# A change to a kernel

A Trainium2 kernel in Tile for eight cores. Each change is traced through the code before it is run; then its result is given, and at the end why.

## The inputs

From the reference program:

~~~python
kernel_name = 'mk_decoder_postln_d1_seqx_r8_268561'
~~~

The reference program's inputs, by name, type and shape, before any split over the cores:

~~~text
x: bfloat16 [16, 128, 256]
ctx_2048: bfloat16 [16, 128, 256]
L0_attn_Wq: bfloat16 [256, 256]
L0_attn_bq: bfloat16 [256]
L0_attn_Wk: bfloat16 [64, 256]
L0_attn_bk: bfloat16 [64]
L0_attn_Wv: bfloat16 [64, 256]
L0_attn_bv: bfloat16 [64]
L0_attn_Wo: bfloat16 [256, 256]
L0_attn_bo: bfloat16 [256]
L0_attn_q_gain: bfloat16 [16]
L0_xattn_time_decay: bfloat16 [256]
L0_xattn_time_first: bfloat16 [256]
L0_ffn_up_weight: bfloat16 [1024, 256]
L0_ffn_down_weight: bfloat16 [256, 1024]
L0_ffn_up_scale: bfloat16 [1024]
L0_ffn_down_scale: bfloat16 [256]
L0_ffn_output_scale: bfloat16 [1]
~~~

## The kernel

This version passes the check below. Lines that stand in the diff are not repeated here, as marked.

~~~python
import numpy as np
import ml_dtypes
from concourse import mybir
BF = mybir.dt.bfloat16
F32 = mybir.dt.float32
ALU = mybir.AluOpType
ACTF = mybir.ActivationFunctionType
AX = mybir.AxisListType
BIG = -1.0e30
NEG = -1.0e38
def input_shard_spec():
    s = ("core_a", "core_b", "hbm")
    return {"x": (s, None, None), "ctx_2048": (s, None, None)}
def _consts():
    bf = ml_dtypes.bfloat16
    p = np.arange(128)
    inv = 1.0 / 10000.0 ** (np.arange(0, 16, 2, dtype=np.float32) / 16)
    fr = np.outer(p.astype(np.float32), inv).astype(np.float32)
    cos, sin = np.cos(fr), np.sin(fr)
    rope = np.zeros((128, 2, 20, 16), np.float32)
    rope[:, 0, :, :8] = cos[:, None]
    rope[:, 0, :, 8:] = cos[:, None]
    rope[:, 1, :, :8] = sin[:, None]
# ... lines 24 to 56 stand in the diff
        xt = cp.tile([128, 2, 256], BF, name="xt")
        ct = cp.tile([128, 2, 256], BF, name="ct")
        wq = cp.tile([128, 2, 256], BF, name="wq")
        wkv = cp.tile([128, 256], BF, name="wkv")
        wo = cp.tile([128, 2, 256], BF, name="wo")
# ... lines 62 to 137 stand in the diff
            V.scalar_tensor_tensor(out=rr[:, b, 0:16], in0=rr[:, b, 0:16], scalar=0.25, in1=gain[:],
                                   op0=ALU.mult, op1=ALU.mult)
        for b in range(2):
            t1 = wk.tile([128, 20, 16], BF, name="t1")
            t2 = wk.tile([128, 20, 16], BF, name="t2")
            V.tensor_mul(out=t1[:], in0=qkb[b][:], in1=rope[:, 0])
            G.tensor_mul(out=t2[:, :, 0:8], in0=qkb[b][:, :, 8:16], in1=rope[:, 1, :, 0:8])
# ... lines 145 to 314 stand in the diff
            xT2 = wk.tile([128, 2, 128], BF, name="xT2")
            V.tensor_copy(out=xT2[:], in_=pt[:])
            hd = wk.tile([128, 8, 128], BF, name="hd")
            for hh in range(2):
                ph = ps.tile([128, 4, 128], F32, tag=("sc", "st")[hh], name="ph")
                for i in range(4):
# ... lines 321 to 345 stand in the diff
~~~

## The check

Each version is built for the chip and then run in the instruction-level simulator with its race detector on. The run must end, and the outputs must be finite and agree with the reference within bounds. A version can fail by a data race, a semaphore race, a deadlock, NaN or inf, wrong values, a read of memory that it has not written, or a refusal by the build. The simulator fills memory that was never written with NaN and refuses most reads of bytes that still belong to an earlier tile. Tile gives a tile its slot at its first write; tiles of one tag take their slots in the order in which the code first writes them, while other ready work may be reordered; a deadlock over slots is found when the kernel is built.

## Change 1, to the kernel above

~~~diff
--- before.py
+++ after.py
@@ -24,33 +24,33 @@
     rope[:, 1, :, 8:] = -sin[:, None]
     ident = np.eye(128, dtype=np.float32)
     r = np.arange(64)
-    q = np.arange(128)
-    qa = (q[None] == r[:, None]).astype(np.float32)
-    qb = (q[None] == 64 + r[:, None]).astype(np.float32)
-    qb[63] = (q < 64)
-    ka = np.where(q[None] > r[:, None], BIG, 0.0)
-    kb = np.where(q[None] > 64 + r[:, None], BIG, 0.0)
-    kb[63] = BIG
-    tail = np.zeros((64, 2, 8, 128), np.float32)
-    tail[:, 0, :4] = qa[:, None]
-    tail[:, 1, :4] = qb[:, None]
-    tail[:, 0, 4:] = ka[:, None]
-    tail[:, 1, 4:] = kb[:, None]
-    sel = np.zeros((4, 4, 128), np.float32)
-    for g in range(4):
-        sel[g, g] = 1.0
+    tail = np.zeros((128, 1088), np.float32)
+    for blk in range(8):
+        if blk < 4:
+            c = ((p[:, None] % 64) == r[None]).astype(np.float32)
+        else:
+            c = np.where((p[:, None] % 64) > r[None], BIG, 0.0)
+        tail[:, blk * 128 + 64:blk * 128 + 128] = c
+    sel = np.zeros((128, 12, 128), np.float32)
+    for pp in range(2):
+        for gp in range(2):
+            sel[pp * 4 + 2 * gp, pp * 2 + gp, 0:64] = 1.0
+            sel[pp * 4 + 2 * gp + 1, pp * 2 + gp, 64:128] = 1.0
+        for g in range(4):
+            sel[pp * 4 + g, 4 + pp * 4 + g, :] = 1.0
     return {
+        "ident": ident.astype(bf),
         "rope": rope.reshape(128, 640).astype(bf),
-        "ident": ident.astype(bf),
-        "tail": tail.reshape(64, 2048).astype(bf),
-        "sel": sel.reshape(4, 512).astype(bf),
+        "tail": tail.astype(bf),
+        "sel": sel.reshape(128, 1536).astype(bf),
     }
 def kernel(tc, ins, outs):
     nc = tc.nc
     out = outs[0]
-    x, ctx = ins["x"], ins["ctx_2048"]
     cst = {k: nc.inline_tensor(v, name="c_" + k) for k, v in _consts().items()}
     V, S, G, T = nc.vector, nc.scalar, nc.gpsimd, nc.tensor
+    ld, la, lg = nc.sync.dma_start, nc.scalar.dma_start, nc.gpsimd.dma_start
+    inp = {k: v[:] for k, v in ins.items()}
     with tc.sbuf_pool(name="cp", bufs=1) as cp, tc.sbuf_pool(name="wk", bufs=2) as wk, \
             tc.psum_pool(name="ps", bufs=2) as ps:
         ident = cp.tile([128, 128], BF, name="ident")
@@ -62,76 +62,89 @@
         up = cp.tile([128, 8, 256], BF, name="up")
         dn = cp.tile([128, 2, 1024], BF, name="dn")
         rope = cp.tile([128, 2, 20, 16], BF, name="rope")
-        sel = cp.tile([4, 4, 128], BF, name="sel")
-        brow = cp.tile([1, 384], BF, name="brow")
-        borow = cp.tile([1, 256], BF, name="borow")
-        rows = cp.tile([12, 128], BF, name="rows")
+        sel = cp.tile([128, 12, 128], BF, name="sel")
+        brow = cp.tile([128, 640], BF, name="brow")
+        rows = cp.tile([4, 128], BF, name="rows")
         gain = cp.tile([128, 16], BF, name="gain")
+        usb = cp.tile([128, 1024], BF, name="usb")
         dsb = cp.tile([128, 256], BF, name="dsb")
         osb = cp.tile([128, 1], BF, name="osb")
-        qk = [[cp.tile([128, 8, 128], BF, name=f"qk{b}{h}") for h in range(2)] for b in range(2)]
-        nc.sync.dma_start(out=ident[:], in_=cst["ident"][:])
-        nc.sync.dma_start(out=xt[:], in_=x[:].rearrange("b p d -> p b d"))
-        nc.scalar.dma_start(out=wq[:], in_=ins["L0_attn_Wq"][:].rearrange("(t p) d -> p t d", p=128))
-        nc.scalar.dma_start(out=wkv[0:64, :], in_=ins["L0_attn_Wk"][:, :])
-        nc.scalar.dma_start(out=wkv[64:128, :], in_=ins["L0_attn_Wv"][:, :])
-        nc.sync.dma_start(out=brow[:, 0:256], in_=ins["L0_attn_bq"][:].unsqueeze(0))
-        nc.sync.dma_start(out=brow[:, 256:320], in_=ins["L0_attn_bk"][:].unsqueeze(0))
-        nc.sync.dma_start(out=brow[:, 320:384], in_=ins["L0_attn_bv"][:].unsqueeze(0))
-        nc.sync.dma_start(out=rope[:].rearrange("p a h d -> p (a h d)"), in_=cst["rope"][:])
-        nc.scalar.dma_start(out=gain[:], in_=ins["L0_attn_q_gain"][:].partition_broadcast(128))
-        for b in range(2):
-            for h in range(2):
-                nc.sync.dma_start(out=qk[b][h][64:128].rearrange("p a k -> p (a k)"),
-                                  in_=cst["tail"][:, h * 1024:(h + 1) * 1024])
-        nc.sync.dma_start(out=sel[:].rearrange("p a k -> p (a k)"), in_=cst["sel"][:])
-        nc.sync.dma_start(out=ct[:], in_=ctx[:].rearrange("b p d -> p b d"))
-        nc.sync.dma_start(out=wo[:], in_=ins["L0_attn_Wo"][:].rearrange("(t p) d -> p t d", p=128))
-        nc.sync.dma_start(out=borow[:], in_=ins["L0_attn_bo"][:].unsqueeze(0))
-        nc.sync.dma_start(out=rows[0:2, :], in_=ins["L0_xattn_time_decay"][:].rearrange("(a p) -> a p", p=128))
-        nc.sync.dma_start(out=rows[2:4, :], in_=ins["L0_xattn_time_first"][:].rearrange("(a p) -> a p", p=128))
-        nc.sync.dma_start(out=rows[4:12, :], in_=ins["L0_ffn_up_scale"][:].rearrange("(a p) -> a p", p=128))
-        nc.sync.dma_start(out=up[:], in_=ins["L0_ffn_up_weight"][:].rearrange("(t p) d -> p t d", p=128))
-        nc.sync.dma_start(out=dn[:], in_=ins["L0_ffn_down_weight"][:].rearrange("(t p) d -> p t d", p=128))
-        nc.sync.dma_start(out=dsb[:], in_=ins["L0_ffn_down_scale"][:].partition_broadcast(128))
-        nc.sync.dma_start(out=osb[:], in_=ins["L0_ffn_output_scale"][:].partition_broadcast(128))
-        ones = cp.tile([1, 128], BF, name="ones")
+        tk = [cp.tile([128, 1088], BF, name=f"tk{b}") for b in range(2)]
+        G.memset(brow[:], 0.0)
+        ld(out=xt[:], in_=inp["x"].rearrange("b p d -> p b d"))
+        la(out=wq[:], in_=inp["L0_attn_Wq"].rearrange("(t p) d -> p t d", p=128))
+        ld(out=ident[:], in_=cst["ident"][:])
+        la(out=wkv[0:64, :], in_=inp["L0_attn_Wk"])
+        ld(out=wkv[64:128, :], in_=inp["L0_attn_Wv"])
+        lg(out=brow[0:1, 0:256], in_=inp["L0_attn_bq"].unsqueeze(0))
+        lg(out=brow[0:1, 256:320], in_=inp["L0_attn_bk"].unsqueeze(0))
+        lg(out=brow[0:1, 320:384], in_=inp["L0_attn_bv"].unsqueeze(0))
+        ld(out=rope[:].rearrange("p a h d -> p (a h d)"), in_=cst["rope"][:])
+        ld(out=gain[:], in_=inp["L0_attn_q_gain"].partition_broadcast(128))
+        for b in range(2):
+            ld(out=tk[b][:], in_=cst["tail"][:])
+        ld(out=sel[:].rearrange("p a k -> p (a k)"), in_=cst["sel"][:])
+        ld(out=up[:], in_=inp["L0_ffn_up_weight"].rearrange("(t p) d -> p t d", p=128))
+        lg(out=brow[0:1, 384:640], in_=inp["L0_attn_bo"].unsqueeze(0))
+        ld(out=wo[:], in_=inp["L0_attn_Wo"].rearrange("(t p) d -> p t d", p=128))
+        ld(out=dn[:], in_=inp["L0_ffn_down_weight"].rearrange("(t p) d -> p t d", p=128))
+        ld(out=ct[:], in_=inp["ctx_2048"].rearrange("b p d -> p b d"))
+        ld(out=rows[0:2, :], in_=inp["L0_xattn_time_decay"].rearrange("(a p) -> a p", p=128))
+        ld(out=rows[2:4, :], in_=inp["L0_xattn_time_first"].rearrange("(a p) -> a p", p=128))
+        ld(out=usb[:], in_=inp["L0_ffn_up_scale"].partition_broadcast(128))
+        ld(out=dsb[:], in_=inp["L0_ffn_down_scale"].partition_broadcast(128))
+        ld(out=osb[:], in_=inp["L0_ffn_output_scale"].partition_broadcast(128))
+        ones = cp.tile([128, 128], BF, name="ones")
         V.memset(ones[:], 1.0)
         mhalf = cp.tile([128, 1], F32, name="mhalf")
-        G.memset(mhalf[:], -0.5)
+        V.memset(mhalf[:], -0.5)
         epsq = cp.tile([128, 1], F32, name="epsq")
         V.memset(epsq[:], 1.1920929e-07)
-        tk = [cp.tile([128, 576], BF, name=f"tk{b}") for b in range(2)]
-        for b in range(2):
-            G.memset(tk[b][:], 0.0)
-        xT = [cp.tile([128, 2, 128], BF, name=f"xT{b}") for b in range(2)]
+        nm = [cp.tile([128, 2, 128], BF, name=f"nm{b}") for b in range(2)]
+        ka = [cp.tile([128, 4, 64], BF, name=f"ka{b}") for b in range(2)]
+        kb = [cp.tile([128, 4, 128], BF, name=f"kb{b}") for b in range(2)]
+        va = [cp.tile([128, 2, 2, 17], BF, name=f"va{b}") for b in range(2)]
+        vb = [cp.tile([128, 4, 17], BF, name=f"vb{b}") for b in range(2)]
+        for b in range(2):
+            V.memset(nm[b][:], 0.0)
+            V.memset(kb[b][64:128, :, 0:64], 0.0)
+            V.memset(va[b][:], 0.0)
+            V.memset(va[b][0:64, :, 0, 16:17], 1.0)
+            V.memset(va[b][64:128, :, 1, 16:17], 1.0)
+            V.memset(vb[b][:, :, 16:17], 1.0)
+        xT = [cp.tile([128, 2, 192], BF, name=f"xT{b}") for b in range(2)]
+        wT = cp.tile([128, 2, 384], BF, name="wT")
         for b in range(2):
             pt = ps.tile([128, 2, 128], BF, tag="tp", name="pt")
             for t in range(2):
                 T.transpose(pt[:, t, :], xt[:, b, t * 128:(t + 1) * 128], ident[:])
-            V.tensor_copy(out=xT[b][:], in_=pt[:])
-        wT = cp.tile([128, 2, 384], BF, name="wT")
+            V.tensor_copy(out=xT[b][:, :, 64:192], in_=pt[:])
+            V.tensor_copy(out=xT[b][:, :, 0:64], in_=pt[:, :, 0:64])
         for t in range(2):
-            pt = ps.tile([128, 384], BF, tag="tp", name="pt")
+            pt = ps.tile([128, 384], BF, tag=("sc", "st")[t], name="pt")
             for e in range(2):
                 T.transpose(pt[:, e * 128:(e + 1) * 128], wq[:, e, t * 128:(t + 1) * 128], ident[:])
             T.transpose(pt[:, 256:384], wkv[:, t * 128:(t + 1) * 128], ident[:])
             S.copy(out=wT[:, t, :], in_=pt[:])
-        v1 = [cp.tile([128, 4, 17], BF, name=f"v1{b}") for b in range(2)]
         qkb = [cp.tile([128, 20, 16], BF, name=f"qkb{b}") for b in range(2)]
         rr = cp.tile([128, 2, 20], F32, name="rr")
         ss = cp.tile([128, 2, 20], F32, name="ss")
         for b in range(2):
-            pq = ps.tile([128, 384], F32, tag="acc", name="pq")
-            T.matmul(pq[:], lhsT=xT[b][:, 0, :], rhs=wT[:, 0, :], start=True, stop=False)
-            T.matmul(pq[:], lhsT=xT[b][:, 1, :], rhs=wT[:, 1, :], start=False, stop=False)
-            T.matmul(pq[:], lhsT=ones[:], rhs=brow[:], start=False, stop=True)
+            pq = ps.tile([128, 448], F32, tag="acc", name="pq")
+            T.matmul(pq[:, 0:384], lhsT=xT[b][:, 0, 64:192], rhs=wT[:, 0, :], start=True, stop=False)
+            T.matmul(pq[:, 0:384], lhsT=xT[b][:, 1, 64:192], rhs=wT[:, 1, :], start=False, stop=False)
+            T.matmul(pq[:, 0:384], lhsT=ones[:], rhs=brow[:, 0:384], start=False, stop=False)
+            for t in range(2):
+                T.matmul(pq[:, 384:448], lhsT=xT[b][:, t, 0:128], rhs=wT[:, t, 320:384], start=False, stop=False)
+            T.matmul(pq[:, 384:448], lhsT=ones[:], rhs=brow[:, 320:384], start=False, stop=True)
             sq = wk.tile([128, 320], F32, name="sq")
             S.activation(out=sq[:], in_=pq[:, 0:320], func=ACTF.Square)
             V.tensor_copy(out=qkb[b][:].rearrange("p h d -> p (h d)"), in_=pq[:, 0:320])
-            V.memset(v1[b][:, :, 16:17], 1.0)
-            V.tensor_copy(out=v1[b][:, :, 0:16], in_=pq[:, 320:384].rearrange("p (g d) -> p g d", d=16))
             V.tensor_reduce(out=ss[:, b, :], in_=sq[:].rearrange("p (h d) -> p h d", d=16), axis=AX.X, op=ALU.add)
+            S.copy(out=vb[b][:, :, 0:16], in_=pq[:, 320:384].rearrange("p (g d) -> p g d", d=16))
+            for i in range(2):
+                S.copy(out=va[b][i * 64:(i + 1) * 64, :, i, 0:16],
+                       in_=pq[i * 64:(i + 1) * 64, 384:448].rearrange("p (a i d) -> p a i d", i=2, d=16)[:, :, i, :])
         S.activation(out=rr[:], in_=ss[:], func=ACTF.Sqrt, bias=epsq[:], scale=1.0 / 16)
         V.reciprocal(out=rr[:], in_=rr[:])
         for b in range(2):
@@ -145,170 +158,208 @@
             G.tensor_mul(out=t2[:, :, 8:16], in0=qkb[b][:, :, 0:8], in1=rope[:, 1, :, 8:16])
             V.tensor_add(out=t1[:], in0=t1[:], in1=t2[:])
             V.tensor_mul(
-                out=tk[b][:, 0:256].rearrange("p (j g d) -> p g j d", j=4, g=4),
+                out=tk[b][:, 0:512].rearrange("p (j x) -> p j x", j=4)[:, :, 0:64]
+                    .rearrange("p j (g d) -> p g j d", g=4),
                 in0=t1[:, 0:16, :].rearrange("p (g j) d -> p g j d", g=4),
                 in1=rr[:, b, 0:16].rearrange("p (g j) -> p g j", g=4).unsqueeze(3).to_broadcast([128, 4, 4, 16]))
             V.tensor_mul(
-                out=tk[b][:, 256:576].rearrange("p (g x) -> p g x", x=80)[:, :, 0:16],
+                out=tk[b][:, 512:1088].rearrange("p (g x) -> p g x", x=144)[:, :, 0:16],
                 in0=t1[:, 16:20, :],
                 in1=rr[:, b, 16:20].unsqueeze(2).to_broadcast([128, 4, 16]))
-        for b in range(2):
-            pt = ps.tile([64, 8, 128], BF, tag="tp", name="pt")
+        qT = [cp.tile([128, 2, 4, 64], BF, name=f"qT{b}") for b in range(2)]
+        for b in range(2):
+            pt = ps.tile([128, 8, 128], BF, tag="tp", name="pt")
             for blk in range(8):
-                T.transpose(pt[:, blk, :], tk[b][:, blk * 64:(blk + 1) * 64], ident[:])
-            V.tensor_copy(out=qk[b][0][0:64], in_=pt[:])
-            S.copy(out=qk[b][1][0:64], in_=pt[:])
-        ctT = [cp.tile([128, 2, 128], BF, name=f"ctT{b}") for b in range(2)]
-        for b in range(2):
-            pt = ps.tile([128, 2, 128], BF, tag="tp", name="pt")
-            for t in range(2):
-                T.transpose(pt[:, t, :], ct[:, b, t * 128:(t + 1) * 128], ident[:])
-            S.copy(out=ctT[b][:], in_=pt[:])
-        cols = cp.tile([128, 12], F32, name="cols")
-        pt = ps.tile([128, 12], BF, tag="tp", name="pt")
-        T.transpose(pt[:], rows[:], ident[0:12, 0:12])
-        S.copy(out=cols[:], in_=pt[:])
-        edec = cp.tile([128, 2], F32, name="edec")
-        S.activation(out=edec[:], in_=cols[:, 0:2], func=ACTF.Exp)
-        cc = cp.tile([128, 2], F32, name="cc")
-        V.tensor_sub(out=cc[:], in0=edec[:], in1=cols[:, 2:4])
-        wneg = cp.tile([128, 2, 128], F32, name="wneg")
-        G.memset(wneg[:], 0.0)
-        for t in range(2):
-            G.tensor_scalar(out=wneg[:, t, :], in0=wneg[:, t, :], scalar1=edec[:, t:t + 1], scalar2=-1.0,
-                            op0=ALU.add, op1=ALU.mult)
-            G.memset(wneg[:, t, 127:128], NEG)
-        woT = cp.tile([128, 2, 256], BF, name="woT")
-        for t in range(2):
-            pt = ps.tile([128, 256], BF, tag="tp", name="pt")
-            for e in range(2):
-                T.transpose(pt[:, e * 128:(e + 1) * 128], wo[:, e, t * 128:(t + 1) * 128], ident[:])
-            S.copy(out=woT[:, t, :], in_=pt[:])
+                T.transpose(pt[:, blk, :], tk[b][:, blk * 128:(blk + 1) * 128], ident[:])
+            S.copy(out=qT[b][:].rearrange("p c j q -> p j c q"), in_=pt[:, 0:4, :].rearrange("p j (c q) -> p j c q", c=2))
+            V.tensor_copy(out=ka[b][:], in_=pt[:, 4:8, 0:64])
+            V.tensor_copy(out=kb[b][:, :, 64:128], in_=pt[:, 4:8, 64:128])
+            S.copy(out=kb[b][0:64, :, 0:64], in_=pt[0:64, 4:8, 0:64])
         def layernorm(src, dst):
             st = wk.tile([128, 6], F32, tag="st6", name="st")
             mv = wk.tile([128, 2], F32, tag="mv", name="mv")
-            rs = wk.tile([128, 1], F32, tag="rs", name="rs")
+            rs = wk.tile([128, 2], F32, tag="rs", name="rs")
             V.bn_stats(out=st[:], in_=src)
             V.bn_aggr(out=mv[:], in_=st[:])
-            G.tensor_scalar_add(out=rs[:], in0=mv[:, 1:2], scalar1=1e-5)
-            G.tensor_tensor(out=rs[:], in0=rs[:], in1=mhalf[:], op=ALU.pow)
-            V.tensor_scalar(out=dst, in0=src, scalar1=mv[:, 0:1], scalar2=rs[:], op0=ALU.subtract, op1=ALU.mult)
+            V.tensor_scalar_add(out=rs[:, 0:1], in0=mv[:, 1:2], scalar1=1e-5)
+            G.tensor_tensor(out=rs[:, 0:1], in0=rs[:, 0:1], in1=mhalf[:], op=ALU.pow)
+            G.tensor_scalar(out=rs[:, 1:2], in0=mv[:, 0:1], scalar1=rs[:, 0:1], scalar2=-1.0,
+                            op0=ALU.mult, op1=ALU.mult)
+            S.activation(out=dst, in_=src, func=ACTF.Identity, scale=rs[:, 0:1], bias=rs[:, 1:2])
         x1 = [cp.tile([128, 256], BF, name=f"x1{b}") for b in range(2)]
-        for b in range(2):
-            qa, qb = qk[b]
-            po = ps.tile([128, 4, 4, 17], F32, tag="acc", name="po")
-            for j in range(4):
-                psc = ps.tile([128, 4, 128], F32, tag="sc", name="psc")
-                T.matmul(psc[:, :, 0:64], lhsT=qa[:, j, :], rhs=qa[:, 4:8, 0:64], start=True, stop=True)
-                T.matmul(psc[:, :, 64:128], lhsT=qb[:, j, :], rhs=qb[:, 4:8, 64:128], start=True, stop=True)
-                nm = wk.tile([128, 4], BF, name="nm")
-                V.tensor_reduce(out=nm[:], in_=psc[:], axis=AX.X, op=ALU.max, negate=True)
-                pm = ps.tile([4, 128], BF, tag="tp", name="pm")
-                T.transpose(pm[:], nm[:], ident[:])
-                mt = wk.tile([4, 128], BF, name="mt")
+        woT = cp.tile([128, 2, 256], BF, name="woT")
+        def scores(b):
+            pa_ = ps.tile([128, 2, 4, 64], F32, tag="sc", name="pa_")
+            for p in range(2):
+                T.matmul(pa_[:, p], lhsT=qT[b][:, 0, 2 * p:2 * p + 2, :], rhs=ka[b][:], start=True, stop=True)
+            V.tensor_reduce(out=nm[b][:, 0, 0:8].rearrange("p (a g) -> p a g", a=2), in_=pa_[:], axis=AX.X,
+                            op=ALU.max, negate=True)
+            for p in range(2):
+                pb_ = ps.tile([128, 4, 128], F32, tag="sc", name="pb_")
+                T.matmul(pb_[:], lhsT=qT[b][:, 1, 2 * p:2 * p + 2, :], rhs=kb[b][:], start=True, stop=True)
+                V.tensor_reduce(out=nm[b][:, 1, 4 * p:4 * p + 4], in_=pb_[:], axis=AX.X, op=ALU.max, negate=True)
+        def softmax_av(b):
+            mts = []
+            for h in range(2):
+                pm = ps.tile([128, 128], BF, tag="tp", name="pm")
+                T.transpose(pm[:], nm[b][:, h, :], ident[:])
+                mt = wk.tile([128, 128], BF, tag=f"mt{h}", name="mt")
                 V.tensor_copy(out=mt[:], in_=pm[:])
-                pst = ps.tile([128, 4, 128], F32, tag="st", name="pst")
-                first = True
-                for g in range(4):
-                    T.matmul(pst[:, g, 0:64], lhsT=qa[:, 4 + g, :], rhs=qa[:, j, 0:64], start=first, stop=False)
-                    first = False
-                    T.matmul(pst[:, g, 64:128], lhsT=qb[:, 4 + g, :], rhs=qb[:, j, 64:128], start=False, stop=False)
-                for g in range(4):
-                    T.matmul(pst[:, g, :], lhsT=sel[:, g, :], rhs=mt[:], start=False, stop=(g == 3))
-                pe = wk.tile([128, 4, 128], BF, name="pe")
+                mts.append(mt)
+            po = ps.tile([128, 2, 2, 4, 17], F32, tag="acc", name="po")
+            pst = ps.tile([128, 2, 4, 64], F32, tag="st", name="pst")
+            for gp in range(2):
+                T.matmul(pst[:, gp], lhsT=ka[b][:, 2 * gp:2 * gp + 2, :], rhs=qT[b][:, 0],
+                         start=(gp == 0), stop=False)
+            for gp in range(2):
+                for p in range(2):
+                    T.matmul(pst[:, gp, 2 * p:2 * p + 2, :], lhsT=sel[:, p * 2 + gp, :], rhs=mts[0][:],
+                             start=False, stop=(gp == 1 and p == 1))
+            pe = wk.tile([128, 2, 4, 64], BF, tag="pea", name="pe")
+            S.activation(out=pe[:], in_=pst[:], func=ACTF.Exp)
+            for gp in range(2):
+                for p in range(2):
+                    T.matmul(po[:, 0, p, 2 * gp:2 * gp + 2, :], lhsT=pe[:, gp, 2 * p:2 * p + 2, :],
+                             rhs=va[b][:, gp], start=True, stop=True)
+            for gp in range(2):
+                pst = ps.tile([128, 2, 4, 64], F32, tag="st", name="pst")
+                for i in range(2):
+                    T.matmul(pst[:, i], lhsT=kb[b][:, 2 * gp + i, :], rhs=qT[b][:, 1],
+                             start=(i == 0), stop=False)
+                for i in range(2):
+                    for p in range(2):
+                        T.matmul(pst[:, i, 2 * p:2 * p + 2, :], lhsT=sel[:, 4 + p * 4 + 2 * gp + i, :], rhs=mts[1][:],
+                                 start=False, stop=(i == 1 and p == 1))
+                pe = wk.tile([128, 2, 4, 64], BF, tag="peb", name="pe")
                 S.activation(out=pe[:], in_=pst[:], func=ACTF.Exp)
-                for g in range(4):
-                    T.matmul(po[:, g, j, :], lhsT=pe[:, g, :], rhs=v1[b][:, g, :], start=True, stop=True)
-            rec = wk.tile([128, 4, 4], F32, name="rec")
-            V.reciprocal(out=rec[:], in_=po[:, :, :, 16])
-            on = wk.tile([128, 16, 16], BF, name="on")
-            V.tensor_mul(out=on[:], in0=po[:].rearrange("p g j d -> p (g j) d")[:, :, 0:16],
-                         in1=rec[:].rearrange("p g j -> p (g j)").unsqueeze(2).to_broadcast([128, 16, 16]))
+                for i in range(2):
+                    for p in range(2):
+                        T.matmul(po[:, 1, p, 2 * gp + i, :], lhsT=pe[:, i, 2 * p:2 * p + 2, :],
+                                 rhs=vb[b][:, 2 * gp + i, :], start=True, stop=True)
+            pov = po[:].rearrange("q c p g d -> q (c p g) d")
+            rec = wk.tile([128, 16], F32, name="rec")
+            V.reciprocal(out=rec[:], in_=pov[:, :, 16])
+            on = wk.tile([128, 2, 128], BF, name="on")
+            V.tensor_mul(out=on[:].rearrange("q c (h d) -> q (c h) d", d=16), in0=pov[:, :, 0:16],
+                         in1=rec[:].unsqueeze(2).to_broadcast([128, 16, 16]))
             pt = ps.tile([128, 2, 128], BF, tag="tp", name="pt")
-            for t in range(2):
-                T.transpose(pt[:, t, :], on[:].rearrange("p h d -> p (h d)")[:, t * 128:(t + 1) * 128], ident[:])
+            for c in range(2):
+                T.transpose(pt[:, :, c * 64:(c + 1) * 64], on[:, c, :], ident[:])
             oT = wk.tile([128, 2, 128], BF, name="oT")
             S.copy(out=oT[:], in_=pt[:])
             pa = ps.tile([128, 256], F32, tag="acc", name="pa")
             T.matmul(pa[:], lhsT=ident[:], rhs=xt[:, b, :], start=True, stop=False)
-            T.matmul(pa[:], lhsT=ones[:], rhs=borow[:], start=False, stop=False)
+            T.matmul(pa[:], lhsT=ones[:], rhs=brow[:, 384:640], start=False, stop=False)
             T.matmul(pa[:], lhsT=oT[:, 0, :], rhs=woT[:, 0, :], start=False, stop=False)
             T.matmul(pa[:], lhsT=oT[:, 1, :], rhs=woT[:, 1, :], start=False, stop=True)
             layernorm(pa[:], x1[b][:])
         upT = cp.tile([128, 2, 8, 128], BF, name="upT")
-        for t in range(2):
-            for hh in range(2):
-                pt = ps.tile([128, 4, 128], BF, tag="tp", name="pt")
-                for i in range(4):
-                    T.transpose(pt[:, i, :], up[:, hh * 4 + i, t * 128:(t + 1) * 128], ident[:])
-                S.activation(out=upT[:, t, hh * 4:hh * 4 + 4, :], in_=pt[:], func=ACTF.Sign)
+        dnT = cp.tile([128, 8, 256], BF, name="dnT")
         dsc = cp.tile([128, 256], BF, name="dsc")
-        G.tensor_mul(out=dsc[:], in0=dsb[:], in1=osb[:].to_broadcast([128, 256]))
-        dnT = cp.tile([128, 8, 256], BF, name="dnT")
-        for hh in range(4):
-            pt = ps.tile([128, 2, 256], BF, tag="tp", name="pt")
-            for i in range(2):
+        def prep_up():
+            for t in range(2):
+                for hh in range(2):
+                    pt = ps.tile([128, 4, 128], BF, tag="tp", name="pt")
+                    for i in range(4):
+                        T.transpose(pt[:, i, :], up[:, hh * 4 + i, t * 128:(t + 1) * 128], ident[:])
+                    sl = upT[:, t, hh * 4:hh * 4 + 4, :]
+                    S.activation(out=sl, in_=pt[:], func=ACTF.Sign)
+                    G.tensor_mul(out=sl, in0=sl, in1=usb[:, hh * 512:hh * 512 + 512].rearrange("p (a b) -> p a b", a=4))
+        def prep_dn():
+            G.tensor_mul(out=dsc[:], in0=dsb[:], in1=osb[:].to_broadcast([128, 256]))
+            for hh in range(4):
+                pt = ps.tile([128, 2, 256], BF, tag="tp", name="pt")
+                for i in range(2):
+                    for t in range(2):
+                        h = hh * 2 + i
+                        T.transpose(pt[:, i, t * 128:(t + 1) * 128], dn[:, t, h * 128:(h + 1) * 128], ident[:])
+                sl = dnT[:, hh * 2:hh * 2 + 2, :]
+                S.activation(out=sl, in_=pt[:], func=ACTF.Sign)
+                G.tensor_mul(out=sl, in0=sl, in1=dsc[:].unsqueeze(1).to_broadcast([128, 2, 256]))
+        ctT = [cp.tile([128, 2, 128], BF, name=f"ctT{b}") for b in range(2)]
+        cols = cp.tile([128, 4], F32, name="cols")
+        edec = cp.tile([128, 2], F32, name="edec")
+        ccp = cp.tile([128, 2], F32, name="ccp")
+        ccn = cp.tile([128, 2], F32, name="ccn")
+        wneg = cp.tile([128, 2, 128], F32, name="wneg")
+        def prep_wkv():
+            for b in range(2):
+                pt = ps.tile([128, 2, 128], BF, tag="tp", name="pt")
                 for t in range(2):
-                    h = hh * 2 + i
-                    T.transpose(pt[:, i, t * 128:(t + 1) * 128], dn[:, t, h * 128:(h + 1) * 128], ident[:])
-            S.activation(out=dnT[:, hh * 2:hh * 2 + 2, :], in_=pt[:], func=ACTF.Sign)
-            G.tensor_mul(out=dnT[:, hh * 2:hh * 2 + 2, :], in0=dnT[:, hh * 2:hh * 2 + 2, :],
-                         in1=dsc[:].unsqueeze(1).to_broadcast([128, 2, 256]))
+                    T.transpose(pt[:, t, :], ct[:, b, t * 128:(t + 1) * 128], ident[:])
+                S.copy(out=ctT[b][:], in_=pt[:])
+            pt = ps.tile([128, 4], BF, tag="tp", name="pt")
+            T.transpose(pt[:], rows[:], ident[0:4, 0:4])
+            S.copy(out=cols[:], in_=pt[:])
+            S.activation(out=edec[:], in_=cols[:, 0:2], func=ACTF.Exp)
+            G.tensor_sub(out=ccp[:], in0=edec[:], in1=cols[:, 2:4])
+            G.tensor_sub(out=ccn[:], in0=cols[:, 2:4], in1=edec[:])
+            G.memset(wneg[:], 0.0)
+            for t in range(2):
+                G.tensor_scalar(out=wneg[:, t, :], in0=wneg[:, t, :], scalar1=edec[:, t:t + 1], scalar2=-1.0,
+                                op0=ALU.add, op1=ALU.mult)
+                G.memset(wneg[:, t, 127:128], NEG)
+        def prep_wo():
+            wop = cp.tile([128, 2, 2, 128], BF, name="wop")
+            for e in range(2):
+                for a in range(2):
+                    G.tensor_copy(out=wop[:, e, :, a * 64:a * 64 + 64].rearrange("p x (g d) -> p x g d", g=4),
+                                  in_=wo[:, e, :].rearrange("p (g a x d) -> p a x g d", g=4, a=2, x=2)[:, a])
+            for jj in range(2):
+                pt = ps.tile([128, 256], BF, tag="tp", name="pt")
+                for e in range(2):
+                    T.transpose(pt[:, e * 128:(e + 1) * 128], wop[:, e, jj, :], ident[:])
+                S.copy(out=woT[:, jj, :], in_=pt[:])
         x2 = [cp.tile([128, 256], BF, name=f"x2{b}") for b in range(2)]
         z = [cp.tile([128, 257], F32, name=f"z{b}") for b in range(2)]
-        aa = [cp.tile([128, 257], F32, name=f"aa{b}") for b in range(2)]
-        bb = [cp.tile([128, 257], F32, name=f"bb{b}") for b in range(2)]
+        ab = [cp.tile([128, 2, 258], BF, name=f"ab{b}") for b in range(2)]
         for b in range(2):
             G.memset(z[b][:, 0:1], NEG)
-            G.memset(aa[b][:, 0:1], 0.0)
-            G.memset(bb[b][:, 0:1], 0.0)
-        for b in range(2):
+            G.memset(ab[b][:, :, 0:2], 0.0)
+        def wkv_layer(b):
             vT = ctT[b][:].rearrange("p t s -> p (t s)")
-            pt = ps.tile([128, 2, 128], BF, tag="tp", name="pt")
-            for t in range(2):
-                T.transpose(pt[:, t, :], x1[b][:, t * 128:(t + 1) * 128], ident[:])
-            kT = wk.tile([128, 256], BF, name="kT")
-            S.copy(out=kT[:], in_=pt[:].rearrange("p t s -> p (t s)"))
-            V.tensor_tensor_scan(out=z[b][:, 1:257], data0=kT[:], data1=wneg[:].rearrange("p t s -> p (t s)"),
+            pt = ps.tile([128, 256], BF, tag="tp", name="pt")
+            for t in range(2):
+                T.transpose(pt[:, t * 128:(t + 1) * 128], x1[b][:, t * 128:(t + 1) * 128], ident[:])
+            V.tensor_tensor_scan(out=z[b][:, 1:257], data0=pt[:], data1=wneg[:].rearrange("p t s -> p (t s)"),
                                  initial=NEG, op0=ALU.max, op1=ALU.add)
             d1 = wk.tile([128, 256], F32, name="d1")
-            V.tensor_sub(out=d1[:], in0=z[b][:, 0:256], in1=kT[:])
-            ar = wk.tile([128, 4, 256], F32, name="ar")
-            V.tensor_scalar(out=ar[:, 0, :], in0=d1[:], scalar1=0.0, scalar2=None, op0=ALU.min)
-            V.tensor_scalar(out=ar[:, 1, :], in0=d1[:], scalar1=0.0, scalar2=None, op0=ALU.max)
+            V.tensor_sub(out=d1[:], in0=z[b][:, 0:256], in1=pt[:])
+            ex = wk.tile([128, 2, 256], BF, name="ex")
+            ey = wk.tile([128, 2, 256], BF, name="ey")
+            S.activation(out=ex[:, 1, :], in_=d1[:], func=ACTF.Exp, scale=-1.0)
+            S.activation(out=ex[:, 0, :], in_=d1[:], func=ACTF.Exp)
             for t in range(2):
                 sl = slice(t * 128, (t + 1) * 128)
-                G.tensor_scalar(out=ar[:, 2, sl], in0=d1[:, sl], scalar1=cc[:, t:t + 1], scalar2=0.0,
-                                op0=ALU.add, op1=ALU.min)
-                G.tensor_scalar(out=ar[:, 3, sl], in0=d1[:, sl], scalar1=cc[:, t:t + 1], scalar2=0.0,
-                                op0=ALU.add, op1=ALU.max)
-            ex = wk.tile([128, 4, 256], BF, name="ex")
-            for i in range(4):
-                S.activation(out=ex[:, i, :], in_=ar[:, i, :], func=ACTF.Exp, scale=(1.0, -1.0)[i % 2])
-            ev = wk.tile([128, 2, 256], BF, name="ev")
-            V.tensor_mul(out=ev[:, 0, :], in0=ex[:, 1, :], in1=vT)
-            V.tensor_tensor_scan(out=bb[b][:, 1:257], data0=ex[:, 0, :], data1=ex[:, 1, :], initial=0.0,
+                S.activation(out=ey[:, 0, sl], in_=d1[:, sl], func=ACTF.Exp, bias=ccp[:, t:t + 1])
+                S.activation(out=ey[:, 1, sl], in_=d1[:, sl], func=ACTF.Exp, scale=-1.0, bias=ccn[:, t:t + 1])
+            V.tensor_scalar_min(out=ex[:], in0=ex[:], scalar1=1.0)
+            ev = wk.tile([128, 256], BF, name="ev")
+            V.tensor_mul(out=ev[:], in0=ex[:, 1, :], in1=vT)
+            V.tensor_tensor_scan(out=ab[b][:, 0, 2:258], data0=ex[:, 0, :], data1=ex[:, 1, :], initial=0.0,
                                  op0=ALU.mult, op1=ALU.add)
-            V.tensor_tensor_scan(out=aa[b][:, 1:257], data0=ex[:, 0, :], data1=ev[:, 0, :], initial=0.0,
+            V.tensor_tensor_scan(out=ab[b][:, 1, 2:258], data0=ex[:, 0, :], data1=ev[:], initial=0.0,
                                  op0=ALU.mult, op1=ALU.add)
-            G.tensor_mul(out=ev[:, 1, :], in0=ex[:, 3, :], in1=vT)
-            den = wk.tile([128, 256], F32, name="den")
-            num = wk.tile([128, 256], F32, name="num")
-            V.tensor_mul(out=den[:], in0=ex[:, 2, :], in1=bb[b][:, 0:256])
-            V.tensor_add(out=den[:], in0=den[:], in1=ex[:, 3, :])
-            V.reciprocal(out=den[:], in_=den[:])
-            G.tensor_mul(out=num[:], in0=ex[:, 2, :], in1=aa[b][:, 0:256])
-            G.tensor_add(out=num[:], in0=num[:], in1=ev[:, 1, :])
+            e2 = wk.tile([128, 2, 256], BF, name="e2")
+            V.tensor_scalar_min(out=ey[:, 0, :], in0=ey[:, 0, :], scalar1=1.0)
+            V.tensor_scalar_min(out=e2[:, 0, :], in0=ey[:, 1, :], scalar1=1.0)
+            V.tensor_mul(out=e2[:, 1, :], in0=e2[:, 0, :], in1=vT)
+            nd = wk.tile([128, 2, 256], BF, name="nd")
+            V.tensor_mul(out=nd[:], in0=ab[b][:, :, 1:257], in1=ey[:, 0, :].unsqueeze(1).to_broadcast([128, 2, 256]))
+            V.tensor_add(out=nd[:], in0=nd[:], in1=e2[:])
+            rc = wk.tile([128, 256], F32, name="rc")
+            V.reciprocal(out=rc[:], in_=nd[:, 0, :])
             y = wk.tile([128, 256], BF, name="y")
-            V.tensor_mul(out=y[:], in0=num[:], in1=den[:])
+            V.tensor_mul(out=y[:], in0=nd[:, 1, :], in1=rc[:])
             pa = ps.tile([128, 256], F32, tag="acc", name="pa")
             T.matmul(pa[:], lhsT=ident[:], rhs=x1[b][:], start=True, stop=False)
             for t in range(2):
                 T.matmul(pa[:, t * 128:(t + 1) * 128], lhsT=y[:, t * 128:(t + 1) * 128], rhs=ident[:],
                          start=False, stop=(t == 1))
             layernorm(pa[:], x2[b][:])
-        mine = cp.tile([128, 2, 256], BF, name="mine")
-        for b in range(2):
+        mine = [cp.tile([128, 256], BF, name=f"mine{b}") for b in range(2)]
+        every = [cp.tile([128, 8, 256], BF, name=f"every{b}") for b in range(2)]
+        def ffn_layer(b):
             pt = ps.tile([128, 2, 128], BF, tag="tp", name="pt")
             for t in range(2):
                 T.transpose(pt[:, t, :], x2[b][:, t * 128:(t + 1) * 128], ident[:])
@@ -321,25 +372,36 @@
                     h = hh * 4 + i
                     T.matmul(ph[:, i, :], lhsT=upT[:, 0, h, :], rhs=xT2[:, 0, :], start=True, stop=False)
                     T.matmul(ph[:, i, :], lhsT=upT[:, 1, h, :], rhs=xT2[:, 1, :], start=False, stop=True)
-                for i in range(4):
-                    h = hh * 4 + i
-                    if hh == 0:
-                        V.tensor_scalar(out=hd[:, h, :], in0=ph[:, i, :], scalar1=cols[:, 4 + h:5 + h], scalar2=0.0,
-                                        op0=ALU.mult, op1=ALU.max)
-                    else:
-                        S.activation(out=hd[:, h, :], in_=ph[:, i, :], func=ACTF.Relu, scale=cols[:, 4 + h:5 + h])
+                if hh == 0:
+                    V.tensor_scalar_max(out=hd[:, 0:4, :], in0=ph[:], scalar1=0.0)
+                else:
+                    S.activation(out=hd[:, 4:8, :], in_=ph[:], func=ACTF.Relu)
             pa = ps.tile([128, 256], F32, tag="acc", name="pa")
             T.matmul(pa[:], lhsT=ident[:], rhs=x2[b][:], start=True, stop=False)
             for h in range(8):
                 T.matmul(pa[:], lhsT=hd[:, h, :], rhs=dnT[:, h, :], start=False, stop=(h == 7))
-            layernorm(pa[:], mine[:, b, :])
-        every = cp.tile([128, 8, 512], BF, name="every")
-        with tc.collective(replica_groups=[list(range(8))], shared_outs=[every[:]], sems=1) as cc_:
-            (recv,) = cc_.sems
-            inc = cc_.remote_dma_broadcast_einops(every[:], mine[:].rearrange("p b d -> p (b d)"), remote_sem=recv,
-                                                  repeat="R p f -> S p R f")
-            cc_.wait_inc(recv, inc, acquire=[every[:]])
-        for r in range(8):
-            (nc.sync if r % 2 else nc.scalar).dma_start(
-                out=out[2 * r:2 * r + 2].rearrange("b p d -> p b d"),
-                in_=every[:, r, :].rearrange("p (b d) -> p b d", b=2))
+            layernorm(pa[:], mine[b][:])
+        scores(0)
+        prep_wo()
+        softmax_av(0)
+        prep_up()
+        scores(1)
+        prep_wkv()
+        softmax_av(1)
+        wkv_layer(0)
+        prep_dn()
+        wkv_layer(1)
+        ffn_layer(0)
+        ffn_layer(1)
+        with tc.collective(replica_groups=[list(range(8))], shared_outs=[every[0][:], every[1][:]], sems=2) as cc_:
+            incs = []
+            for b in range(2):
+                incs.append(cc_.remote_dma_broadcast_einops(every[b][:], mine[b][:], remote_sem=cc_.sems[b],
+                                                            repeat="R p f -> S p R f"))
+            for b in range(2):
+                cc_.wait_inc(cc_.sems[b], incs[b], acquire=[every[b][:]])
+        for b in range(2):
+            for h in range(2):
+                (nc.sync, nc.scalar)[h].dma_start(
+                    out=out[:].rearrange("(r b) p d -> b p r d", b=2)[b, :, 4 * h:4 * h + 4, :],
+                    in_=every[b][:, 4 * h:4 * h + 4, :])
~~~

### Trace

1. The diff in order:
   - Constants: `tail` becomes [128,1088], `sel` becomes [128,12,128].
   - Loads: `ld`/`la`/`lg` aliases; `brow` [128,640] zeroed then partly loaded; `rows` [4,128]; new `usb`; `tk` loaded with the tail.
   - Setup: `ones` [128,128]; new `nm`, `ka`, `kb`, `va`, `vb`; `xT` 192 wide; `wT` transposes move to tags sc and st.
   - Projection: `pq` is 448 wide with a second V product.
   - Attention: `qT`, `scores`, `softmax_av`, permuted `woT`.
   - Layernorm: the final step goes to ScalarE.
   - Preparations become functions, with the up scale folded into `upT`.
   - WKV: clamps follow the exponentials; `ab` is bf16.
   - FFN relu is merged; the collective is split over two buffers and two semaphores; the stores are split.

2. Tail and `tk`. Block 0 constants land in columns 64:128, block 7 in 960:1024, inside 1088. K goes to `tk[b][:, 512:1088]` with x=144: group 0 at 512, group 1 at 656 (= 640+16), group 3 at 944 (= 896+48). Thus in block 4+g the K values sit at columns 16g to 16g+15, matching Q's `(g d)` order. The other columns of 0:64 in K blocks hold the DMA's zeros. The DMA and the later multiply write the same tile, and Tile orders them.

3. Masks. After transposition, rows 64:128 of `qT` are one-hot in query mod 64, and those rows of `ka` hold BIG where key > r. The product adds BIG exactly for key > query. For `kb`, columns 64:128 come from `pt[:, 4:8, 64:128]`. Columns 0:64 get rows 0:64 by `S.copy` and rows 64:128 by `V.memset(kb[b][64:128, :, 0:64], 0.0)`. Every byte is written and no earlier key is masked.

4. Bias by `ones` with K=128. Could rows 1 to 127 of `brow` be unwritten? `G.memset(brow[:], 0.0)` covers all 640 columns, and the DMAs write row 0 only. The sum over partitions is therefore the bias.

5. `pq`, 448 fp32 = 1792 bytes, one bank. The first matmul has start=True and clears the bank's bits; columns 384:448 are first touched with start=False. As the Trainium skill's PSUM page states, a matmul without `first_mm` overwrites where the bit is clear, so the second region starts correctly. Its lhsT `xT[b][:, t, 0:128]` is positions 0..63 followed by 0..63, so partitions 64:128 hold V of keys 0..63. The copy for i=1 reads partitions 64:128 and takes groups 1 and 3. `va` off-diagonal entries stay zero and the ones columns lie at (0:64, i=0) and (64:128, i=1).

6. Scores. `pa_` [128,2,4,64] is 2048 bytes, one bank; each product is complete in one matmul, so its neighbour's bit clear loses nothing. Output partitions are (j', q). `nm[:,0,p*4+g]` and `nm[:,1,4p+g]` are filled; the other columns are zeroed, so the [128,128] transposes read defined data. The bf16 reduction is a maximum, not a sum.

7. `sel`. For p=1, gp=1 the index is 3, with ones at rows 6 and 7 (halves 0:64 and 64:128); `mts[0]` rows 6 and 7 are p=1, g=2 and 3. For the second chunk, p=1, g=3 gives index 11, the last of 12, row 7. First trip p=0, g=0 gives index 4, row 0. Both agree with `nm`.

8. `pst`. Only the first matmul of each bank has start=True; the second half starts on clear bits and the `sel` products then add. `po` is 272 fp32 = 1088 bytes and each slice is one complete matmul. Over c, p and g all 16 slices of 17 are written before `V.reciprocal`. That reads one PSUM tensor; the later multiply reads PSUM and SBUF, which is legal.

9. Head order. `on[:, c]` has columns (p g d) and partitions (j' q). The transpose writes `pt[:, :, c * 64:(c + 1) * 64]`, runs of 64 bf16 starting at byte 0 or 128: even and word-aligned, so pairs stay whole. The output has two free dims against a 128-wide input; the counts agree, and the Trainium skill does not say that ranks must. `wop` uses `(g a x d)` with a=p, x=j', so head = 4g+2a+x = 4g+j, and its columns (a g d) match `oT`.

10. Layernorm. bias = mean·rs·(-1) and scale = rs gives (x-mean)·rs. GpSimd touches only SBUF tiles; VectorE and ScalarE read `pa`'s bank, and Tile serializes them.

11. WKV. `z[:, 0]` is -1e38, so `d1[:, 0]` is about -1e38 and `S.activation(out=ex[:, 1, :], in_=d1[:], func=ACTF.Exp, scale=-1.0)` yields +inf at column 0, and again at column 128. Does it spread? `V.tensor_scalar_min(out=ex[:], in0=ex[:], scalar1=1.0)` turns it into 1 before any product; `ey[:, 1]` likewise goes through a min into `e2`. No inf·0 is formed. A check on every intermediate would reject this; the stated check names finite outputs. This remains an open risk.

12. Recurrence. min(exp(d),1) = exp(min(d,0)), and `ccn` = -`ccp`, so the four factors are the old ones. The scans write 2:258 and the read is 1:257, so position s sees the state after s-1. Position 0 reads the zeroed column 1. At 128 the factor exp(-1e38) is 0, cutting the previous half. The denominator is bounded away from zero, since at least one weight is 1. The bf16 state adds rounding only. The scan takes one PSUM input, `pt`, and one SBUF input.

13. FFN. `usb[:, hh*512...]` matches hidden index (hh*4+i)·128+c; the scale multiplies the weights before the relu, as before. `dnT` is written by `prep_dn` before `ffn_layer(0)`; `woT`, `ctT`, `wneg` and `cols` are written before their readers by the call order.

14. Slots. PSUM tags sc, st, tp and acc with 2 buffers are 8 banks. In `softmax_av`, `po` holds one acc slot and `pa` takes the other. `pm` is freed by its copy, before the later `pt`. In `scores`, the third sc tile waits only for the reduction of `pa_`. No cycle appears.

15. Collective. Two sems, each with one broadcast and one wait with its own increment and `acquire`. Stores read `every[b][:, 4h:4h+4]` into `out[2r+b]`; 4 stores cover all 16 rows once.

16. Weighing: shapes, masks, head order and writers agree throughout. The riskiest access is the infinite `ex[:, 1, 0]`, closed for values by `V.tensor_scalar_min(out=ex[:], ...)`. The forecast is a pass; should it fail, inf on the way is the likeliest, then a builder objection to an operand shape.

Verdict before the run: it passes the check (chance of passing: 62 in 100).

### Result

The version produced NaN or inf.

~~~text
concourse.bass_interp.WorkerFailure: Worker process crashed during simulation: 1 (exit code 1), 2 (exit code 1), 3 (exit code 1), 4 (exit code 1), 5 (exit code 1), 6 (exit code 1), 7 (exit code 1), 8 (exit code 1)
Worker 1 raised bass_rust.NonfiniteError: dt.float32@d1_529_set:[[256, 128], [1, 256]]_acted has 256 nonfinite elements, 0.78125%
(The other workers' errors are in this exception's `raised`, and on stderr.)
~~~

## Trying a fix

Step 11 found this: the 256 nonfinite elements of `d1_529_set` are 128 partitions times columns 0 and 128, 0.78125% of [128, 256], where Exp with `scale=-1.0` overflows before any min. A floor on `d1` covers all four exponentials, the `ey[:, 1, sl]` ones included.

~~~diff
--- before.py
+++ after.py
@@ -326,4 +326,5 @@
             d1 = wk.tile([128, 256], F32, name="d1")
             V.tensor_sub(out=d1[:], in0=z[b][:, 0:256], in1=pt[:])
+            V.tensor_scalar_max(out=d1[:], in0=d1[:], scalar1=-60.0)
             ex = wk.tile([128, 2, 256], BF, name="ex")
             ey = wk.tile([128, 2, 256], BF, name="ey")
~~~

With `d1` at least -60, exp(-d1) stays near 1e26, finite in bf16, and the later min still gives 1. At column 128 the old half is scaled by about 1e-26, which is negligible. The remaining risk is a fault that the stop hid in the feed-forward part, the collective or the bf16 accuracy. Chance of passing: 82 in 100.

The patched version passed the check.

The run confirms that a floor on `d1` before the exponentials cures the overflow; the patched version was not run on a chip. The change's order stays, with one VectorE instruction added per layer. Given up is the exact zero at column 128, now a factor near 1e-26 in `ex[:, 0, :]`. The headroom for `ccn` depends on the inputs; clamping each argument at 0 after its bias would need no such margin.

## Why change 1 failed

The deciding rule comes from the check's own list, borne out by the message: a nonfinite activation result ends the run, whether or not a later instruction bounds it. Before the change, `ar`, built with `ALU.min` and `ALU.max` against 0.0, kept the argument of each of the four WKV exponentials at or below zero.

On a chip no harm is shown: the large value would be cut to 1 by the later min before any product, so only the checker objects.

The trace in hindsight. Step 11 went wrong in its conclusion. It found the exact activation and both columns, and then wrote "A check on every intermediate would reject this; the stated check names finite outputs". It assumed that only outputs are examined. The failure list names "NaN or inf" without limiting it to outputs.

Step 12's identity min(exp(d),1) = exp(min(d,0)) holds for the value but not for the intermediate. Step 16 repeated the error by calling the infinity closed "for values" and ranking a pass first.

To carry over. When a change moves a clamp from an exponential's argument to its result, put the sentinel values (here -1e38, negated by the scale) through the activation alone. An inf there fails this check even if the next instruction bounds it.
